# A change to a kernel

A Trainium2 kernel in raw Bass. Each change is traced through the code before it is run; then its result is given, and at the end why.

## The inputs

From the reference program:

~~~python
kernel_name = 'mk_prb_d1_jaxref_r8_82943a'
_drawn_inputs = setup_inputs
def setup_inputs(seed: int=0):
    np.random.seed(seed)
    _w = jnp.asarray
    def _L0_attn_setup():
        import jax, jax.numpy as jnp
        import numpy as np
        EPS_RMS = 1.1920929e-07
        def rms_norm(x):
            ms = jnp.mean(jnp.square(x), axis=-1, keepdims=True)
            return x * jax.lax.rsqrt(ms + EPS_RMS)
        def parallel_prefix_matmul(M):
            B, T = (M.shape[0], M.shape[1])
            T_pad = 1 << (T - 1).bit_length()
            if T_pad != T:
                eye = jnp.broadcast_to(jnp.eye(2, dtype=M.dtype), (B, T_pad - T, M.shape[2], 2, 2))
                M = jnp.concatenate([M, eye], axis=1)
            S = M
            stride = 1
            while stride < T_pad:
                prod = jnp.matmul(S[:, stride:], S[:, :T_pad - stride])
                S = jnp.concatenate([S[:, :stride], prod], axis=1)
                stride *= 2
            return S[:, :T]
        key = jax.random.key(seed)
        k1, k2, k3, k4 = jax.random.split(key, 4)
        B, T, D, k = (4, 256, 128, 32)
        x = jax.random.normal(k1, (B, T, D), dtype=jnp.float32)
        W_m = jax.random.normal(k2, (k * 4, D), dtype=jnp.float32) / np.sqrt(D)
        v_vec = jax.random.normal(k3, (k, 2, 1), dtype=jnp.float32) * 0.02
        W_proj = jax.random.normal(k4, (D, k * 2), dtype=jnp.float32) / np.sqrt(k * 2)
        out_scale = jnp.ones((D,), dtype=jnp.float32)
        return {'x': x, 'W_m': W_m, 'v_vec': v_vec, 'W_proj': W_proj, 'out_scale': out_scale}
    _L0_attn_in = _L0_attn_setup()
    def _L0_ffn_setup():
        import jax, jax.numpy as jnp
        import numpy as np
        N_EMBD = 128
        N_STATE = 512
        key = jax.random.key(seed)
        k_x, k_w1, k_b1, k_w2, k_b2 = jax.random.split(key, 5)
        x = jax.random.normal(k_x, (4, 256, N_EMBD), dtype=jnp.float32)
        w1 = jax.random.normal(k_w1, (N_EMBD, N_STATE), dtype=jnp.float32) * (1.0 / np.sqrt(N_EMBD))
        b1 = jax.random.normal(k_b1, (N_STATE,), dtype=jnp.float32) * 0.02
        w2 = jax.random.normal(k_w2, (N_STATE, N_EMBD), dtype=jnp.float32) * (1.0 / np.sqrt(N_STATE))
        b2 = jax.random.normal(k_b2, (N_EMBD,), dtype=jnp.float32) * 0.02
        return {'x': x, 'w1': w1, 'b1': b1, 'w2': w2, 'b2': b2}
    _L0_ffn_in = _L0_ffn_setup()
    _d = {'L0_attn_x': _L0_attn_in['x'], 'L0_attn_W_m': _L0_attn_in['W_m'], 'L0_attn_v_vec': _L0_attn_in['v_vec'], 'L0_attn_W_proj': _L0_attn_in['W_proj'], 'L0_attn_out_scale': _L0_attn_in['out_scale'], 'L0_ffn_w1': _L0_ffn_in['w1'], 'L0_ffn_b1': _L0_ffn_in['b1'], 'L0_ffn_w2': _L0_ffn_in['w2'], 'L0_ffn_b2': _L0_ffn_in['b2']}
    _x0 = _d['L0_attn_x']
    _d['L0_attn_x'] = jax.random.normal(jax.random.fold_in(jax.random.key(seed), 1), (16, 256, 128), dtype=_x0.dtype)
    del _x0
    return _d
def setup_inputs(seed=0):
    import zlib
    import numpy as np
    out = dict(_drawn_inputs(seed))
    spreads = {'L0_attn_out_scale': (1.0, 0.6)}
    factors = {'L0_attn_W_m': 8.0,
     'L0_attn_v_vec': 8.0,
     'L0_attn_W_proj': 8.0,
     'L0_ffn_b1': 8.0,
     'L0_ffn_b2': 5.83}
    for name, (base, spread) in spreads.items():
        noise = np.random.default_rng([zlib.crc32(name.encode()), seed]).standard_normal(out[name].shape)
        drawn = base * np.exp(spread * noise) if base else spread * noise
        out[name] = jnp.asarray(drawn.astype(out[name].dtype))
    for name, factor in factors.items():
        out[name] = (out[name] * factor).astype(out[name].dtype)
    return out
~~~

## The kernel

This version passes the check below. Lines that stand in the diff are not repeated here, as marked.

~~~python
# ... lines 1 to 3 stand in the diff
F32 = mybir.dt.float32
F32R = mybir.dt.float32r
ALU = mybir.AluOpType
ACT = mybir.ActivationFunctionType
LN_EPS = 1e-5
RMS_EPS = 1.1920929e-07
NORM_FLOOR = 1e-6
RSQRT_MAGIC = float(0x5F1FFFF9)
RSQRT_A, RSQRT_B = 0.703952253, 0.703952253 * 2.38924456
RSQRT_C = 1.5 + 3e-7
WARM_UP = 12
def block_kernel(nc, x, W_m, v_vec, W_proj, out_scale, w1, b1, w2, b2, out):
    B, T, D = x.shape
    K = v_vec.shape[0]
    NH = w1.shape[1]
    P = 128
    G = P // K
    NB = B // G
    NT = T // P
    NJ = NB * NT
    HC = NH // P
    IJ = 4
    CH = G * P
    L = 8
    S = T // L
    CT = P // L
    assert (P, G, NJ, D, NT) == (128, 4, 8, 128, 2) and K * G == P and S == 32
    x_v = x.rearrange("(g b) (h p) d -> b h p g d", g=G, p=P)
    out_v = out.rearrange("(g b) (h p) d -> b h p g d", g=G, p=P)
    ctx = ExitStack()
    with ctx:
        def sb(name, shape, dt=F32):
            return ctx.enter_context(nc.sbuf_tensor(name, shape, dt))
        def sem(name):
            return ctx.enter_context(nc.semaphore(name))
        ident = sb("ident", [P, P])
        wmT = sb("wmT", [P, IJ * K])
        w1_sb = sb("w1_sb", [P, NH])
        w1_hi = sb("w1_hi", [P, NH], F32R)
        w1_lo = sb("w1_lo", [P, NH], F32R)
# ... lines 44 to 52 stand in the diff
        stats = sb("stats", [P, NJ, G, 6])
        mv = sb("mv", [P, NJ, G, 2])
        sd = sb("sd", [P, NJ, G])
        rstd = sb("rstd", [P, NJ, G])
        nmr = sb("nmr", [P, NJ, G])
        ms_a = sb("ms_a", [P, NJ, G])
        ms_b = sb("ms_b", [P, NJ, G])
        floor = sb("floor", [P, NJ, G])
        xT = sb("xT", [P, 4, CH])
        xT_hi = sb("xT_hi", [P, 4, CH], F32R)
        xT_lo = sb("xT_lo", [P, 4, CH], F32R)
        sq = sb("sq", [P, 2, G, IJ, K])
# ... lines 65 to 70 stand in the diff
        rb = sb("rb", [P, 2 * G, K])
        winv = sb("winv", [P, 2, G, K])
        Mn = sb("Mn", [P, 2, IJ, G, K])
        MT = sb("MT", [P, NB, L, IJ, S])
        ST = sb("ST", [P, NB, L, 2, 2, S])
        PR = sb("PR", [P, 2, 2, 2, 2, 2, S])
        CP = sb("CP", [P, 2, 2, 2, 2, S // 2])
        SEG2 = sb("SEG2", [P, 2, 2, 2, S // 2])
        SEG4 = sb("SEG4", [P, 2, 2, 2, S // 4])
        SEG8 = sb("SEG8", [P, 2, 2, 2, S // 8])
# ... lines 81 to 97 stand in the diff
        m_done, sq_ready = sem("m_done"), sem("sq_ready")
        nsq_step, nsq_ready, rsqrt_step = sem("nsq_step"), sem("nsq_ready"), sem("rsqrt_step")
        winv_ready, mn_ready = sem("winv_ready"), sem("mn_ready")
        mt_done, mt_ready = sem("mt_done"), sem("mt_ready")
        prod_ready, state_ready = sem("prod_ready"), sem("state_ready")
        seg_step, h_ready = sem("seg_step"), sem("h_ready")
        f1_done, gelu_ready = sem("f1_done"), sem("gelu_ready")
# ... lines 105 to 117 stand in the diff
                sp.dma_start(x_sb[:, j], x_v[j // NT, j % NT]).then_inc(x_loaded[j], 16)
                if j == 1:
# ... lines 120 to 136 stand in the diff
            nc.gpsimd.memset(ident[:, :], 0.0).then_inc(zeroed, 1)
            pool.wait_ge(zeroed, 1)
# ... lines 139 to 173 stand in the diff
                act.wait_ge(mv_ready, p + 1)
                js = slice(2 * p, 2 * p + 2)
                nc.scalar.activation(sd[:, js], mv[:, js, :, 1], ACT.Sqrt, bias=LN_EPS).then_inc(sd_ready, 1)
            def take_xT(j):
# ... lines 178 to 183 stand in the diff
                nc.scalar.copy(xT_hi[:, j % 4], ps[T_BANK[j % 2]][:, :]).then_inc(hi_ready, 1)
            def squares(j):
                act.wait_ge(m_done, j + 1)
                if j >= 2:
# ... lines 188 to 194 stand in the diff
                last.then_inc(xn_ready, 1)
            def take_MT(j):
                lane = (j % NT) * CT
                act.wait_ge(mt_done, j + 1)
                src = ps[M_BANK[j % 2]][:, :].rearrange("p (a c l) -> p a l c", a=IJ, l=L)
                dst = MT[:, j // NT, :, :, lane:lane + CT].rearrange("p l a c -> p a l c")
                nc.scalar.copy(dst, src).then_inc(mt_ready, 1)
            def gelus(j, blocks=range(HC)):
                for c in blocks:
                    act.wait_ge(f1_done, HC * j + c + 1)
                    nc.scalar.activation(g_sb[:, c, j], ps[F_BANK[c % 2]][:, :], ACT.Gelu,
                                         bias=b1_sb[:, c:c + 1]).then_inc(gelu_ready, 1)
            std_dev(0)
            normalise_x(1)
# ... lines 209 to 245 stand in the diff
            def matrices(j):
                pe.wait_ge(xT_ready, j + 1)
                if j == 0:
                    pe.wait_ge(wm_loaded, 16)
                if j >= 2:
                    pe.wait_ge(mt_ready, j - 1)
                for g in range(G):
                    mm = nc.tensor.matmul(ps[M_BANK[j % 2]][:, g * P:(g + 1) * P], xT[:, j % 4, g * P:(g + 1) * P],
                                          wmT[:, :], start=True, stop=True)
                mm.then_inc(m_done, 1)
            def transpose_M(j):
                pe.wait_ge(mn_ready, j + 1)
                for a in range(IJ):
                    mm = nc.tensor.transpose(ps[M_BANK[j % 2]][:, a * P:(a + 1) * P], Mn[:, j % 2, a], ident[:, :])
                mm.then_inc(mt_done, 1)
            def ffn_in(j, blocks=range(HC)):
                if j == 0:
                    pe.wait_ge(w1_ready, 1)
                pe.wait_ge(hi_ready, j + 1)
                for c in blocks:
                    if HC * j + c >= 2:
                        pe.wait_ge(gelu_ready, HC * j + c - 1)
                    bank, cols = ps[F_BANK[c % 2]], slice(c * P, (c + 1) * P)
                    nc.tensor.matmul(bank[:, :], w1_hi[:, cols], xT_hi[:, j % 4], start=True, stop=False)
                    nc.tensor.matmul(bank[:, :], w1_lo[:, cols], xT_hi[:, j % 4], start=False, stop=False)
                    if c == 0:
                        pe.wait_ge(lo_ready, j + 1)
                    nc.tensor.matmul(bank[:, :], w1_hi[:, cols], xT_lo[:, j % 4], start=False,
                                     stop=True).then_inc(f1_done, 1)
            def ffn_out(j):
                bank = ps[O_BANK[j]]
                if j == 0:
                    pe.wait_ge(w2_loaded, 16)
                pe.wait_ge(gelu_ready, HC * (j + 1))
# ... lines 280 to 286 stand in the diff
                for g in range(G):
                    for c in range(HC):
# ... lines 289 to 301 stand in the diff
                nc.tensor.matmul(ps[F_BANK[0]][:, 0:P], ident[:, :], ident[:, :], start=True, stop=True)
            transpose_x(0)
# ... lines 304 to 351 stand in the diff
                nc.vector.reciprocal(rstd[:, js], sd[:, js]).then_inc(rstd_ready, 1)
                dve.wait_ge(rstd_ready, p + 1)
                nc.vector.scalar_tensor_tensor(nmr[:, js], mv[:, js, :, 0], -1.0, rstd[:, js],
                                               ALU.mult, ALU.mult).then_inc(nmr_ready, 1)
            def normalise_x(j):
# ... lines 357 to 369 stand in the diff
                nc.vector.tensor_tensor(sq2[:, :, :, :], s4[:, :, 0:2], s4[:, :, 2:4], ALU.add).then_inc(nsq_step, 1)
                tick()
                dve.wait_ge(nsq_step, 2 * p + 1)
# ... lines 373 to 405 stand in the diff
                    if j >= 2:
                        dve.wait_ge(mt_done, j - 1)
                    src = ps[M_BANK[j % 2]][:, :].rearrange("p (g a k) -> p a g k", g=G, a=IJ)
# ... lines 409 to 418 stand in the diff
                    done = counted("seg", seg_step, nc.vector.tensor_tensor(
                        tmp[:, k, :, :, 0:n], later[:, k].unsqueeze(1).broadcast_to([P, 2, 2, n]),
                        earlier[:, :, k].unsqueeze(2).broadcast_to([P, 2, 2, n]), ALU.mult))
                    yield
                dve.wait_ge(seg_step, done)
                done = counted("seg", seg_step, nc.vector.tensor_tensor(dst, tmp[:, 0, :, :, 0:n],
                                                                        tmp[:, 1, :, :, 0:n], ALU.add))
                yield
                dve.wait_ge(seg_step, done)
            def carry(dst, tmp, mat, vec):
                n = dst.shape[-1]
                done = counted("seg", seg_step, nc.vector.tensor_tensor(
                    tmp[:, :, :, 0:n], mat, vec.unsqueeze(2).broadcast_to([P, 2, 2, n]), ALU.mult))
                yield
                dve.wait_ge(seg_step, done)
                done = counted("seg", seg_step, nc.vector.tensor_tensor(dst, tmp[:, 0, :, 0:n], tmp[:, 1, :, 0:n],
                                                                        ALU.add))
                yield
                dve.wait_ge(seg_step, done)
            def scan(b):
                dve.wait_ge(mt_ready, NT * (b + 1))
                state = counted("state", state_ready, nc.vector.tensor_copy(
                    ST[:, b, 0], MT[:, b, 0].rearrange("p (i c) s -> p c i s", i=2)))
                yield
                for l in range(1, L):
                    pr = PR[:, b % 2, l % 2]
                    m = MT[:, b, l].rearrange("p (i k) s -> p i (k s)", i=2)
                    st = ST[:, b, l - 1].rearrange("p c k s -> p c (k s)")
                    dve.wait_ge(state_ready, state)
                    prod = counted("prod", prod_ready, nc.vector.tensor_tensor(
                        pr.rearrange("p i c k s -> p i c (k s)"), m.unsqueeze(2).broadcast_to([P, 2, 2, 2 * S]),
                        st.unsqueeze(1).broadcast_to([P, 2, 2, 2 * S]), ALU.mult))
                    yield
                    dve.wait_ge(prod_ready, prod)
                    state = counted("state", state_ready, nc.vector.tensor_tensor(
                        ST[:, b, l].rearrange("p c i s -> p i c s"), pr[:, :, :, 0], pr[:, :, :, 1], ALU.add))
                    yield
                tot, hs = ST[:, b, L - 1], HS[:, b]
                s2, s4, s8, cp, hp = SEG2[:, b % 2], SEG4[:, b % 2], SEG8[:, b % 2], CP[:, b % 2], HP[:, b % 2]
                dve.wait_ge(state_ready, state)
                yield from compose(s2, cp, tot[:, :, :, 1::2], tot[:, :, :, 0::2])
                yield from compose(s4, cp, s2[:, :, :, 1::2], s2[:, :, :, 0::2])
                yield from compose(s8, cp, s4[:, :, :, 1::2], s4[:, :, :, 0::2])
                if b == 0:
                    dve.wait_ge(hs_ready, 1)
                for q in range(S // 8 - 1):
                    yield from carry(hs[:, :, 8 * q + 8:8 * q + 9], hp, s8[:, :, :, q:q + 1],
                                     hs[:, :, 8 * q:8 * q + 1])
                yield from carry(hs[:, :, 4::8], hp, s4[:, :, :, 0::2], hs[:, :, 0::8])
                yield from carry(hs[:, :, 2::4], hp, s2[:, :, :, 0::2], hs[:, :, 0::4])
                yield from carry(hs[:, :, 1::2], hp, tot[:, :, :, 0::2], hs[:, :, 0::2])
                lp = MT[:, b].rearrange("p l a s -> p (l a s)").rearrange("p (c l r s) -> p c l r s", c=2, l=L, r=2)
                for c in range(2):
                    done = counted("seg", seg_step, nc.vector.tensor_tensor(
                        lp[:, c], ST[:, b, :, c],
                        hs[:, c].unsqueeze(1).unsqueeze(1).broadcast_to([P, L, 2, S]), ALU.mult))
                    yield
                dve.wait_ge(seg_step, done)
                nc.vector.tensor_tensor(h[:, b].rearrange("p i (c l) -> p l i c", l=L), lp[:, 0], lp[:, 1],
                                        ALU.add).then_inc(h_ready, 1)
                yield
            def output(j):
                dve.wait_ge(y_done, j + 1)
# ... lines 482 to 535 stand in the diff
_OUTS = [((16, 256, 128), 'float32')]
def kernel(**inputs):
    import numpy as _np
    import concourse.bacc as _bacc
    from concourse import mybir as _mybir
    from concourse.bass_utils import run_bass_kernel_spmd as _run
    nc = _bacc.Bacc("TRN2", target_bir_lowering=False, num_devices=1)
    laid = dict(inputs)
    laid['L0_attn_W_m'] = _np.asarray(inputs['L0_attn_W_m']).reshape(32, 4, 128).transpose(2, 1, 0).reshape(128, 128)
    laid['L0_attn_W_proj'] = _np.asarray(inputs['L0_attn_W_proj']).reshape(128, 32, 2).transpose(1, 2, 0)
    laid['L0_ffn_b1'] = _np.asarray(inputs['L0_ffn_b1']).reshape(4, 128).T
    arrays, args = {}, []
    for name in _INS:
        a = _np.ascontiguousarray(laid[name])
        arrays[f"in_{name}_dram"] = a
        args.append(nc.dram_tensor(f"in_{name}_dram", a.shape, _mybir.dt.from_np(a.dtype), kind="ExternalInput").ap())
    for i, (shape, dtype) in enumerate(_OUTS):
        dt = _mybir.dt.from_np(_np.dtype(dtype))
        args.append(nc.dram_tensor(f"out_{i}_dram", shape, dt, kind="ExternalOutput").ap())
    block_kernel(nc, *args)
    r = _run(nc, [arrays], core_ids=[0])
    got = tuple(r.results[0][f"out_{i}_dram"] for i in range(len(_OUTS)))
    return got[0]
~~~

## The check

Each version is built for the chip and then run in the instruction-level simulator with its race detector on. The run must end, and the outputs must be finite and agree with the reference within bounds. A version can fail by a data race, a semaphore race, a deadlock, NaN or inf, wrong values, a read of memory that it has not written, or a refusal by the build. The simulator fills memory that was never written with NaN and refuses most reads of bytes that still belong to an earlier tile.

## Change 1, to the kernel above

~~~diff
--- before.py
+++ after.py
@@ -1,3 +1,4 @@
+import itertools
 from contextlib import ExitStack
 import concourse.bass as bass
 from concourse import mybir
@@ -44,9 +45,9 @@
         w2_sb = sb("w2_sb", [P, HC, D])
         b1_sb = sb("b1_sb", [P, HC])
         b2_sb = sb("b2_sb", [P, D])
-        wp_rep = sb("wp_rep", [P, 2, D])
+        wp_rep = sb("wp_rep", [P, D])
         osc_sb = sb("osc_sb", [P, D])
-        wp_bd = sb("wp_bd", [P, 2, G * D])
+        wp_bd = sb("wp_bd", [P, 2, D])
         v_sb = sb("v_sb", [P, 2])
         x_sb = sb("x_sb", [P, NJ, G, D])
         xn = sb("xn", [P, NJ, G, D])
@@ -65,6 +66,8 @@
         sq2 = sb("sq2", [P, 2 * G, 2, K])
         nsq0 = sb("nsq0", [P, 2 * G, K])
         nsq = sb("nsq", [P, 2 * G, K])
+        vv = sb("vv", [P, 2, 4 * G])
+        lv = sb("lv", [P, 4, 4 * G])
         ry = sb("ry", [P, 2 * G, K])
         ry1 = sb("ry1", [P, 2 * G, K])
         ra = sb("ra", [P, 2 * G, K])
@@ -81,17 +84,18 @@
         HP = sb("HP", [P, 2, 2, 2, S // 2])
         HS = sb("HS", [P, NB, 2, S])
         h = sb("h", [P, NB, 2, T])
+        hr = sb("hr", [P, NB, 2, T])
         g_sb = sb("g_sb", [P, HC, NJ, CH])
         ps = [ctx.enter_context(nc.psum_tensor(f"bank{i}", [P, CH], F32)) for i in range(8)]
         T_BANK, M_BANK, F_BANK, O_BANK = (0, 1), (2, 3), (4, 5), (6, 7, 6, 7, 0, 1, 2, 3)
         x_loaded = [sem(f"x_loaded{j}") for j in range(NJ)]
         wm_loaded, w1_loaded, w2_loaded = sem("wm_loaded"), sem("w1_loaded"), sem("w2_loaded")
-        b_loaded, wp_loaded, v_loaded = sem("b_loaded"), sem("wp_loaded"), sem("v_loaded")
+        b1_loaded, b2_loaded, wp_loaded, v_loaded = sem("b1_loaded"), sem("b2_loaded"), sem("wp_loaded"), sem("v_loaded")
         out_stored = sem("out_stored")
         zeroed, ident_ready = sem("zeroed"), sem("ident_ready")
         bn_done, mv_ready, sd_ready = sem("bn_done"), sem("mv_ready"), sem("sd_ready")
         rstd_ready, nmr_ready, xn_ready = sem("rstd_ready"), sem("nmr_ready"), sem("xn_ready")
-        xn0_ready = sem("xn0_ready")
+        xn_dve_ready = sem("xn_dve_ready")
         ms_step, floor_ready, resid_ready = sem("ms_step"), sem("floor_ready"), sem("resid_ready")
         resid_half = sem("resid_half")
         xT_done, xT_ready, hi_ready, lo_ready = sem("xT_done"), sem("xT_ready"), sem("hi_ready"), sem("lo_ready")
@@ -105,13 +109,15 @@
         y_done, y_ready = sem("y_done"), sem("y_ready")
         w1hi_ready, w1_ready = sem("w1hi_ready"), sem("w1_ready")
         bd_zeroed, bd_ready = sem("bd_zeroed"), sem("bd_ready")
-        hs_ready = sem("hs_ready")
+        hs_ready, hr_ready = sem("hs_ready"), [sem(f"hr_ready{b}") for b in range(NB)]
+        var_ready = sem("var_ready")
+        DVE_XN, ACT_XN = (0, 2, 3), (1, 4, 5, 6, 7)
         block = ctx.enter_context(nc.Block())
         def wait_xn(eng, j):
-            if j == 0:
-                eng.wait_ge(xn0_ready, 1)
+            if j in DVE_XN:
+                eng.wait_ge(xn_dve_ready, DVE_XN.index(j) + 1)
             else:
-                eng.wait_ge(xn_ready, j)
+                eng.wait_ge(xn_ready, ACT_XN.index(j) + 1)
         @block.sync
         def _(sp):
             for j in range(NJ):
@@ -120,17 +126,34 @@
                     sp.dma_start(wmT[:, :], W_m).then_inc(wm_loaded, 16)
                     sp.dma_start(w1_sb[:, :], w1).then_inc(w1_loaded, 16)
                 if j == 3:
-                    sp.dma_start(b1_sb[:, :], b1).then_inc(b_loaded, 16)
-            sp.dma_start(b2_sb[:, :], b2.rearrange("(a d) -> a d", a=1).broadcast_to([P, D])).then_inc(b_loaded, 16)
+                    sp.dma_start(b1_sb[:, :], b1).then_inc(b1_loaded, 16)
+            sp.dma_start(b2_sb[:, :], b2.rearrange("(a d) -> a d", a=1).broadcast_to([P, D])).then_inc(b2_loaded, 16)
             sp.dma_start(w2_sb[:, :, :], w2.rearrange("(c p) e -> p c e", p=P)).then_inc(w2_loaded, 16)
             sp.dma_start(osc_sb[:, :], out_scale.rearrange("(a d) -> a d", a=1).broadcast_to([P, D])
                          ).then_inc(wp_loaded, 16)
             for g in range(G):
-                sp.dma_start(wp_rep[g * K:(g + 1) * K, :, :], W_proj).then_inc(wp_loaded, 16)
+                i, q = g // 2, g % 2
+                sp.dma_start(wp_rep[g * K:(g + 1) * K, :], W_proj[:, i]).then_inc(wp_loaded, 16)
                 sp.dma_start(v_sb[g * K:(g + 1) * K, :], v_vec.rearrange("k i a -> k (i a)")).then_inc(v_loaded, 16)
-            for j in range(NJ):
+            def remap_h(b):
+                sp.wait_ge(h_ready, b + 1)
+                for g2 in range(2):
+                    for i in range(2):
+                        sp.dma_start(hr[64 * i:64 * i + 64, b, g2], h[64 * g2:64 * g2 + 64, b, i]
+                                     ).then_inc(hr_ready[b], 16)
+            def store(j):
                 sp.wait_ge(y_ready, j + 1)
                 sp.dma_start(out_v[j // NT, j % NT], x_sb[:, j]).then_inc(out_stored, 16)
+            remap_h(0)
+            remap_h(1)
+            store(0)
+            store(1)
+            remap_h(2)
+            store(2)
+            store(3)
+            remap_h(3)
+            for j in range(4, NJ):
+                store(j)
             sp.wait_ge(out_stored, 16 * NJ)
         @block.gpsimd
         def _(pool):
@@ -139,35 +162,67 @@
             nc.gpsimd.affine_select(out=ident[:, :], in_=ident[:, :], compare_op=ALU.not_equal, fill=1.0, base=0,
                                     pattern=[[-1, P]], channel_multiplier=1).then_inc(ident_ready, 1)
             nc.gpsimd.memset(wp_bd[:, :, :], 0.0).then_inc(bd_zeroed, 1)
-            for p in range(NB):
-                js = slice(2 * p, 2 * p + 2)
+            def floors(p, n, step):
+                js = slice(2 * p, 2 * (p + n))
                 pool.wait_ge(rstd_ready, p + 1)
                 nc.gpsimd.tensor_tensor(ms_a[:, js], mv[:, js, :, 1], rstd[:, js], ALU.mult).then_inc(ms_step, 1)
-                pool.wait_ge(ms_step, 2 * p + 1)
+                pool.wait_ge(ms_step, 2 * step + 1)
                 nc.gpsimd.tensor_tensor(ms_b[:, js], ms_a[:, js], rstd[:, js], ALU.mult).then_inc(ms_step, 1)
-                pool.wait_ge(ms_step, 2 * p + 2)
+                pool.wait_ge(ms_step, 2 * step + 2)
                 nc.gpsimd.tensor_scalar(floor[:, js], ms_b[:, js], NORM_FLOOR * NORM_FLOOR,
                                         RMS_EPS * NORM_FLOOR * NORM_FLOOR, ALU.mult, ALU.add).then_inc(floor_ready, 1)
-                for j in (2 * p, 2 * p + 1):
-                    wait_xn(pool, j)
-                    nc.gpsimd.tensor_tensor(x_sb[:, j], x_sb[:, j], xn[:, j], ALU.add).then_inc(resid_half, 1)
-            pool.wait_ge(bd_zeroed, 1)
-            pool.wait_ge(wp_loaded, 16 * (1 + G))
-            for g in range(G):
-                rows = slice(g * K, (g + 1) * K)
-                if g == 0:
-                    pool.wait_ge(resid_half, NJ)
-                else:
-                    pool.wait_ge(bd_ready, g)
-                nc.gpsimd.tensor_tensor(wp_bd[rows, :, g * D:(g + 1) * D], wp_rep[rows, :, :],
-                                        osc_sb[rows, :].unsqueeze(1).broadcast_to([K, 2, D]),
-                                        ALU.mult).then_inc(bd_ready, 1)
-            pool.wait_ge(bd_ready, G)
-            pool.wait_ge(b_loaded, 32)
-            for j in range(NJ):
+            def low_part(j):
+                pool.wait_ge(xT_ready, j + 1)
+                pool.wait_ge(hi_ready, j + 1)
+                if j >= 4:
+                    pool.wait_ge(f1_done, HC * (j - 3))
+                nc.gpsimd.tensor_tensor(xT_lo[:, j % 4], xT[:, j % 4], xT_hi[:, j % 4].bitcast(F32),
+                                        ALU.subtract).then_inc(lo_ready, 1)
+            def residual(j):
+                wait_xn(pool, j)
+                nc.gpsimd.tensor_tensor(x_sb[:, j], x_sb[:, j], xn[:, j], ALU.add).then_inc(resid_half, 1)
+            def add_b2(j):
                 pool.wait_ge(resid_half, j + 1)
                 nc.gpsimd.tensor_tensor(x_sb[:, j], x_sb[:, j], b2_sb[:, :].unsqueeze(1).broadcast_to([P, G, D]),
                                         ALU.add).then_inc(resid_ready, 1)
+            pool.wait_ge(w1_loaded, 16)
+            nc.gpsimd.tensor_copy(w1_hi[:, :], w1_sb[:, :]).then_inc(w1hi_ready, 1)
+            pool.wait_ge(w1hi_ready, 1)
+            nc.gpsimd.tensor_tensor(w1_lo[:, :], w1_sb[:, :], w1_hi[:, :].bitcast(F32),
+                                    ALU.subtract).then_inc(w1_ready, 1)
+            floors(0, 1, 0)
+            low_part(0)
+            low_part(1)
+            floors(1, 1, 1)
+            low_part(2)
+            low_part(3)
+            residual(0)
+            residual(1)
+            floors(2, 2, 2)
+            pool.wait_ge(bd_zeroed, 1)
+            pool.wait_ge(wp_loaded, 16 * (1 + G))
+            for r in range(G):
+                rows = slice(r * K, (r + 1) * K)
+                if r == 0:
+                    pool.wait_ge(resid_half, 2)
+                else:
+                    pool.wait_ge(bd_ready, r)
+                nc.gpsimd.tensor_tensor(wp_bd[rows, r % 2], wp_rep[rows, :], osc_sb[rows, :],
+                                        ALU.mult).then_inc(bd_ready, 1)
+            pool.wait_ge(bd_ready, G)
+            low_part(4)
+            low_part(5)
+            pool.wait_ge(b2_loaded, 16)
+            for j in range(2):
+                add_b2(j)
+            residual(2)
+            residual(3)
+            low_part(6)
+            low_part(7)
+            for j in range(4, NJ):
+                residual(j)
+            for j in range(2, NJ):
+                add_b2(j)
         @block.scalar
         def _(act):
             def std_dev(p):
@@ -178,6 +233,7 @@
                 act.wait_ge(xT_done, j + 1)
                 if j >= 4:
                     act.wait_ge(m_done, j - 3)
+                    act.wait_ge(lo_ready, j - 3)
                 nc.scalar.copy(xT[:, j % 4], ps[T_BANK[j % 2]][:, :]).then_inc(xT_ready, 1)
                 if j >= 4:
                     act.wait_ge(f1_done, HC * (j - 3))
@@ -188,7 +244,7 @@
                     act.wait_ge(nsq_step, 2 * (j // 2) - 1)
                 nc.scalar.activation(sq[:, j % 2], ps[M_BANK[j % 2]][:, :], ACT.Square).then_inc(sq_ready, 1)
             def normalise_x(j):
-                act.wait_ge(nmr_ready, j // 2 + 1)
+                act.wait_ge(nmr_ready, min(j // 2, 2) + 1)
                 for g in range(G):
                     last = nc.scalar.activation(xn[:, j, g], x_sb[:, j, g], ACT.Identity, bias=nmr[:, j, g:g + 1],
                                                 scale=rstd[:, j, g:g + 1])
@@ -209,37 +265,52 @@
             take_xT(0)
             std_dev(1)
             take_xT(1)
-            normalise_x(2)
-            std_dev(2)
             squares(0)
             squares(1)
-            std_dev(3)
-            normalise_x(3)
+            act.wait_ge(b1_loaded, 16)
+            gelus(0, (0, 1))
             take_xT(2)
             take_xT(3)
-            act.wait_ge(b_loaded, 32)
-            for p in range(NB):
-                gelus(2 * p)
-                take_MT(2 * p)
-                take_MT(2 * p + 1)
-                gelus(2 * p + 1, (0, 1))
-                if p + 1 < NB:
-                    squares(2 * p + 2)
-                    squares(2 * p + 3)
-                if p + 2 < NB:
-                    normalise_x(2 * p + 4)
-                gelus(2 * p + 1, (2, 3))
-                if p + 2 < NB:
-                    normalise_x(2 * p + 5)
-                    take_xT(2 * p + 4)
-                    take_xT(2 * p + 5)
+            gelus(0, (2, 3))
+            gelus(1)
+            take_MT(0)
+            take_MT(1)
+            normalise_x(4)
+            gelus(2, (0, 1))
+            squares(2)
+            squares(3)
+            gelus(2, (2, 3))
+            normalise_x(5)
+            take_xT(4)
+            take_xT(5)
+            gelus(3)
+            take_MT(2)
+            take_MT(3)
+            normalise_x(6)
+            gelus(4, (0, 1))
+            squares(4)
+            squares(5)
+            gelus(4, (2, 3))
+            normalise_x(7)
+            take_xT(6)
+            take_xT(7)
+            gelus(5)
+            take_MT(4)
+            take_MT(5)
+            gelus(6, (0, 1))
+            squares(6)
+            squares(7)
+            gelus(6, (2, 3))
+            gelus(7)
+            take_MT(6)
+            take_MT(7)
         @block.tensor
         def _(pe):
             def transpose_x(j):
                 wait_xn(pe, j)
                 if j >= 2:
+                    pe.wait_ge(xT_ready, j - 1)
                     pe.wait_ge(hi_ready, j - 1)
-                    pe.wait_ge(lo_ready, j - 1)
                 for g in range(G):
                     mm = nc.tensor.transpose(ps[T_BANK[j % 2]][:, g * P:(g + 1) * P], xn[:, j, g, :], ident[:, :])
                 mm.then_inc(xT_done, 1)
@@ -280,7 +351,7 @@
                 if j in (2, 3):
                     pe.wait_ge(y_ready, j - 1)
                 if j in (4, 5):
-                    pe.wait_ge(lo_ready, NJ)
+                    pe.wait_ge(xT_ready, NJ)
                     pe.wait_ge(hi_ready, NJ)
                 if j in (6, 7):
                     pe.wait_ge(mt_ready, NJ)
@@ -289,13 +360,13 @@
                         nc.tensor.matmul(bank[:, g * D:(g + 1) * D], g_sb[:, c, j, g * P:(g + 1) * P], w2_sb[:, c],
                                          start=(g == 0 and c == 0), stop=False, skip_group_check=True)
             def project(j):
-                pe.wait_ge(h_ready, j // NT + 1)
+                pe.wait_ge(hr_ready[j // NT], 16 * 4)
                 if j == 0:
                     pe.wait_ge(bd_ready, G)
                 bank, tok = ps[O_BANK[j]], slice((j % NT) * P, (j % NT + 1) * P)
-                for i in range(2):
-                    mm = nc.tensor.matmul(bank[:, :], h[:, j // NT, i, tok], wp_bd[:, i],
-                                          start=False, stop=(i == 1), skip_group_check=True)
+                for g2 in range(2):
+                    mm = nc.tensor.matmul(bank[:, g2 * 2 * D:(g2 + 1) * 2 * D], hr[:, j // NT, g2, tok],
+                                          wp_bd[:, :, :], start=False, stop=(g2 == 1), skip_group_check=True)
                 mm.then_inc(y_done, 1)
             pe.wait_ge(ident_ready, 1)
             for _ in range(WARM_UP):
@@ -304,48 +375,76 @@
             transpose_x(1)
             matrices(0)
             matrices(1)
+            ffn_in(0, (0, 1))
             transpose_x(2)
             transpose_x(3)
-            for p in range(NB):
-                ffn_in(2 * p)
-                transpose_M(2 * p)
-                transpose_M(2 * p + 1)
-                ffn_in(2 * p + 1, (0, 1))
-                if p + 1 < NB:
-                    matrices(2 * p + 2)
-                    matrices(2 * p + 3)
-                ffn_in(2 * p + 1, (2, 3))
-                if p + 2 < NB:
-                    transpose_x(2 * p + 4)
-                    transpose_x(2 * p + 5)
-                if p == 1:
-                    ffn_out(0)
-                    ffn_out(1)
-                if p == 2:
-                    project(0)
-                    project(1)
-                    ffn_out(2)
+            ffn_in(0, (2, 3))
+            ffn_in(1)
+            transpose_M(0)
+            transpose_M(1)
+            ffn_in(2, (0, 1))
+            matrices(2)
+            matrices(3)
+            ffn_in(2, (2, 3))
+            ffn_out(0)
+            transpose_x(4)
+            transpose_x(5)
+            ffn_in(3)
+            transpose_M(2)
+            transpose_M(3)
+            ffn_in(4, (0, 1))
+            matrices(4)
+            matrices(5)
+            ffn_in(4, (2, 3))
+            ffn_out(1)
+            transpose_x(6)
+            transpose_x(7)
+            project(0)
+            project(1)
+            ffn_in(5)
+            transpose_M(4)
+            transpose_M(5)
+            ffn_in(6, (0, 1))
+            matrices(6)
+            matrices(7)
+            ffn_in(6, (2, 3))
+            ffn_out(2)
             ffn_out(3)
             project(2)
             project(3)
-            for j in range(4, NJ):
-                ffn_out(j)
-            for j in range(4, NJ):
-                project(j)
+            ffn_in(7)
+            transpose_M(6)
+            transpose_M(7)
+            ffn_out(4)
+            ffn_out(5)
+            project(4)
+            project(5)
+            ffn_out(6)
+            ffn_out(7)
+            project(6)
+            project(7)
         @block.vector
         def _(dve):
-            steps = {"seg": 0, "prod": 0, "state": 0}
-            def moments(p, tick):
+            steps = {"seg": 0, "prod": 0, "state": 0, "rsqrt": 0}
+            def counted(name, sem, ins):
+                ins.then_inc(sem, 1)
+                steps[name] += 1
+                return steps[name]
+            def nothing():
+                pass
+            def moments(p):
                 for j in (2 * p, 2 * p + 1):
                     dve.wait_ge(x_loaded[j], 16)
                     for g in range(G):
                         nc.vector.bn_stats(stats[:, j, g], x_sb[:, j, g]).then_inc(bn_done, 1)
-                        tick()
+                        yield
                 for j in (2 * p, 2 * p + 1):
                     for g in range(G):
                         dve.wait_ge(bn_done, G * j + g + 1)
                         last = nc.vector.bn_aggr(mv[:, j, g], stats[:, j, g])
-                last.then_inc(mv_ready, 1)
+                        if (j, g) == (2 * p + 1, G - 1):
+                            last.then_inc(mv_ready, 1)
+                        yield
             def layernorm_scale(p):
                 js = slice(2 * p, 2 * p + 2)
                 dve.wait_ge(sd_ready, p + 1)
@@ -357,13 +456,7 @@
                 for g in range(G):
                     last = nc.vector.tensor_scalar(xn[:, j, g], x_sb[:, j, g], rstd[:, j, g:g + 1],
                                                    nmr[:, j, g:g + 1], ALU.mult, ALU.add)
-                last.then_inc(xn0_ready, 1)
-            def low_part(j):
-                dve.wait_ge(hi_ready, j + 1)
-                if j >= 4:
-                    dve.wait_ge(f1_done, HC * (j - 3))
-                nc.vector.tensor_tensor(xT_lo[:, j % 4], ps[T_BANK[j % 2]][:, :],
-                                        xT_hi[:, j % 4].bitcast(F32), ALU.subtract).then_inc(lo_ready, 1)
+                last.then_inc(xn_dve_ready, 1)
             def squared_norms(p, tick):
                 s4 = sq[:, :, :, :, :].rearrange("p j g a k -> p (j g) a k")
                 dve.wait_ge(sq_ready, 2 * p + 2)
@@ -373,33 +466,46 @@
                 nc.vector.tensor_tensor(nsq0[:, :, :], sq2[:, :, 0], sq2[:, :, 1], ALU.add).then_inc(nsq_step, 1)
                 tick()
                 dve.wait_ge(nsq_step, 2 * p + 2)
-                dve.wait_ge(floor_ready, p + 1)
+                dve.wait_ge(floor_ready, min(p, 2) + 1)
                 fl = floor[:, 2 * p:2 * p + 2].rearrange("p j g -> p (j g)").unsqueeze(2).broadcast_to([P, 2 * G, K])
                 nc.vector.tensor_tensor(nsq[:, :, :], nsq0[:, :, :], fl, ALU.max).then_inc(nsq_ready, 1)
                 tick()
+            def rsqrt(src, out, y0, y1, t0, t1, tick):
+                n = counted("rsqrt", rsqrt_step, nc.vector.tensor_scalar(
+                    y0.bitcast(mybir.dt.int32), src.bitcast(mybir.dt.int32), -0.5, RSQRT_MAGIC, ALU.mult, ALU.add))
+                tick()
+                for y, nxt, a, b in ((y0, y1, RSQRT_A, RSQRT_B), (y1, out, 0.5, RSQRT_C)):
+                    dve.wait_ge(rsqrt_step, n)
+                    n = counted("rsqrt", rsqrt_step,
+                                nc.vector.scalar_tensor_tensor(t0, y, -a, y, ALU.mult, ALU.mult))
+                    tick()
+                    dve.wait_ge(rsqrt_step, n)
+                    n = counted("rsqrt", rsqrt_step, nc.vector.tensor_tensor(t1, t0, src, ALU.mult))
+                    tick()
+                    dve.wait_ge(rsqrt_step, n)
+                    last = nc.vector.scalar_tensor_tensor(nxt, t1, b, y, ALU.add, ALU.mult)
+                    if nxt is y1:
+                        n = counted("rsqrt", rsqrt_step, last)
+                        tick()
+                return last
             def inverse_norms(p, tick):
                 dve.wait_ge(nsq_ready, p + 1)
-                nc.vector.tensor_scalar(ry[:, :, :].bitcast(mybir.dt.int32), nsq[:, :, :].bitcast(mybir.dt.int32),
-                                        -0.5, RSQRT_MAGIC, ALU.mult, ALU.add).then_inc(rsqrt_step, 1)
-                tick()
-                n = 6 * p + 1
-                out2 = winv[:, :, :, :].rearrange("p j g k -> p (j g) k")
-                for y, nxt, a, b in ((ry, ry1[:, :, :], RSQRT_A, RSQRT_B), (ry1, out2, 0.5, RSQRT_C)):
-                    dve.wait_ge(rsqrt_step, n)
-                    nc.vector.scalar_tensor_tensor(ra[:, :, :], y[:, :, :], -a, y[:, :, :], ALU.mult,
-                                                   ALU.mult).then_inc(rsqrt_step, 1)
-                    tick()
-                    dve.wait_ge(rsqrt_step, n + 1)
-                    nc.vector.tensor_tensor(rb[:, :, :], ra[:, :, :], nsq[:, :, :], ALU.mult).then_inc(rsqrt_step, 1)
-                    tick()
-                    dve.wait_ge(rsqrt_step, n + 2)
-                    last = nc.vector.scalar_tensor_tensor(nxt, rb[:, :, :], b, y[:, :, :], ALU.add, ALU.mult)
-                    if y is ry:
-                        last.then_inc(rsqrt_step, 1)
-                    else:
-                        last.then_inc(winv_ready, 1)
-                    tick()
-                    n += 3
+                rsqrt(nsq[:, :, :], winv[:, :, :, :].rearrange("p j g k -> p (j g) k"), ry[:, :, :], ry1[:, :, :],
+                      ra[:, :, :], rb[:, :, :], tick).then_inc(winv_ready, 1)
+                tick()
+            def late_scales(tick):
+                js = slice(4, NJ)
+                nc.vector.tensor_scalar(vv[:, 0], mv[:, js, :, 1].rearrange("p j g -> p (j g)"), LN_EPS, None,
+                                        ALU.add).then_inc(var_ready, 1)
+                tick()
+                dve.wait_ge(var_ready, 1)
+                rsqrt(vv[:, 0], rstd[:, js].rearrange("p j g -> p (j g)"), lv[:, 0], lv[:, 1], lv[:, 2], lv[:, 3],
+                      tick).then_inc(rstd_ready, 1)
+                tick()
+                dve.wait_ge(rstd_ready, 3)
+                nc.vector.scalar_tensor_tensor(nmr[:, js], mv[:, js, :, 0], -1.0, rstd[:, js],
+                                               ALU.mult, ALU.mult).then_inc(nmr_ready, 1)
+                tick()
             def normalise_M(p, tick):
                 dve.wait_ge(winv_ready, p + 1)
                 for j in (2 * p, 2 * p + 1):
@@ -409,10 +515,6 @@
                     w = winv[:, j % 2].unsqueeze(1).broadcast_to([P, IJ, G, K])
                     nc.vector.tensor_tensor(Mn[:, j % 2], src, w, ALU.mult).then_inc(mn_ready, 1)
                     tick()
-            def counted(name, sem, ins):
-                ins.then_inc(sem, 1)
-                steps[name] += 1
-                return steps[name]
             def compose(dst, tmp, later, earlier):
                 n = dst.shape[-1]
                 for k in range(2):
@@ -482,54 +584,47 @@
                 dve.wait_ge(resid_ready, j + 1)
                 nc.vector.tensor_tensor(x_sb[:, j].rearrange("p g d -> p (g d)"), ps[O_BANK[j]][:, :],
                                         x_sb[:, j].rearrange("p g d -> p (g d)"), ALU.add).then_inc(y_ready, 1)
-            def nothing():
+            for _ in moments(0):
                 pass
-            moments(0, nothing)
             layernorm_scale(0)
             dve.wait_ge(nmr_ready, 1)
             normalise_x(0)
-            moments(1, nothing)
+            for _ in moments(1):
+                pass
             layernorm_scale(1)
-            dve.wait_ge(w1_loaded, 16)
-            nc.vector.tensor_copy(w1_hi[:, :], w1_sb[:, :]).then_inc(w1hi_ready, 1)
-            low_part(0)
-            low_part(1)
-            dve.wait_ge(w1hi_ready, 1)
-            nc.vector.tensor_tensor(w1_lo[:, :], w1_sb[:, :], w1_hi[:, :].bitcast(F32),
-                                    ALU.subtract).then_inc(w1_ready, 1)
-            moments(2, nothing)
-            layernorm_scale(2)
-            moments(3, nothing)
-            layernorm_scale(3)
+            dve.wait_ge(nmr_ready, 2)
+            normalise_x(2)
+            normalise_x(3)
+            late = itertools.chain(moments(2), moments(3))
+            def tick():
+                next(late, None)
+                next(late, None)
+            squared_norms(0, tick)
+            inverse_norms(0, tick)
+            normalise_M(0, nothing)
+            for _ in late:
+                pass
+            dve.wait_ge(mv_ready, NB)
+            late_scales(nothing)
             dve.wait_ge(v_loaded, 16 * G)
             nc.vector.tensor_copy(HS[:, :, :, 0], v_sb[:, :].unsqueeze(1).broadcast_to([P, NB, 2])).then_inc(hs_ready, 1)
-            squared_norms(0, nothing)
-            inverse_norms(0, nothing)
-            normalise_M(0, nothing)
-            low_part(2)
-            low_part(3)
             for p in range(NB - 1):
                 scan_p = scan(p)
                 def tick():
                     next(scan_p, None)
-                tick()
+                for _ in range(6):
+                    tick()
                 squared_norms(p + 1, tick)
                 inverse_norms(p + 1, tick)
                 normalise_M(p + 1, tick)
-                if p + 2 < NB:
-                    low_part(2 * p + 4)
-                    tick()
-                    low_part(2 * p + 5)
-                    tick()
-                    for _ in scan_p:
-                        pass
-                    if p >= 1:
-                        output(2 * p - 2)
-                        output(2 * p - 1)
-            scan_last = scan(NB - 1)
-            for _ in scan_last:
-                next(scan_p, None)
-            for j in range(2, NJ):
+                for _ in scan_p:
+                    pass
+                if p >= 1:
+                    output(2 * p - 2)
+                    output(2 * p - 1)
+            for _ in scan(NB - 1):
+                pass
+            for j in range(4, NJ):
                 output(j)
 _INS = ['L0_attn_x', 'L0_attn_W_m', 'L0_attn_v_vec', 'L0_attn_W_proj', 'L0_attn_out_scale',
         'L0_ffn_w1', 'L0_ffn_b1', 'L0_ffn_w2', 'L0_ffn_b2']
~~~

### Trace

1. The diff in order.
 - `itertools` is imported. `wp_rep` becomes [P, D] and `wp_bd` [P, 2, D]. `vv`, `lv` and `hr` are new in SBUF.
 - `b_loaded` is split into `b1_loaded` and `b2_loaded`; `xn_dve_ready`, `var_ready` and `hr_ready[4]` are new; `wait_xn` uses index tables.
 - SP: W_proj is loaded by half; `remap_h` and `store` are interleaved.
 - Pool: takes `w1_hi`, `w1_lo` and `low_part`; `floors`, `residual`, `add_b2` and the `wp_bd` fill are reordered.
 - Act: `take_xT` gains a `lo_ready` wait, `normalise_x` uses min(j // 2, 2), and the order is unrolled.
 - PE: `transpose_x` waits on `xT_ready`, `project` reads `hr`, and the order is unrolled.
 - DVE: moments is a generator, rsqrt is shared, `late_scales` is new, and each scan finishes inside its own trip.

2. Space, bytes per partition. Constants through `v_sb`, w1 copies included: 11800. `x_sb` and `xn` 32768, giving 44568. Statistics 1792, giving 46360. Three xT buffers 24576, giving 70936. `sq` 4096, `sq2` 2048, seven 1024-byte norm buffers 7168, `vv` and `lv` 384, giving 84632. `Mn` 4096, `MT` and `ST` 32768, `PR` 4096, `CP` 1024, SEG 896, `HP` 512, `HS` 1024, giving 129048. `h` and `hr` 16384, `g_sb` 65536, giving 210968. The Trainium skill's SBUF page gives about 208 KiB usable, about 212,800 bytes, so about 1,800 remain. It fits, with little slack for small constants.

3. Is the projection still the same sum? The remap puts h[64*g2+32*q+k, b, i] at hr[64*i+32*q+k, b, g2]. `wp_rep` row block r holds `W_proj[:, r // 2]`, so i = r//2 and q = r%2. `wp_bd[rows, r % 2]` is nonzero only in column half q. The output goes to columns g2*256 + q*128 = (2*g2+q)*128, the column block of group g. For g=3, i=1: g2=1, q=1, source partitions 96..127, hr partitions 96..127, `wp_bd` r=3 half 1, columns 384..511. It matches, and the contraction covers both i. The three-dimensional moving operand has 256 elements, equal to the output width.

4. Accumulation bits: `ffn_out` starts only at g=0, c=0, which clears the whole bank, and its matmuls then set all 512 columns. Both halves of `project` use start=False and add. Only the second half has stop; the PSUM page of the Trainium skill says last_mm has no observable effect, and the group check is skipped here.

5. Who writes `hr` before it is read? DVE's last scan add increments `h_ready`; SP waits b+1, then four DMAs add 16 each to `hr_ready[b]`, and PE waits for 64, the full total of four disjoint copies. No other batch increments that semaphore, so no partial total can meet the wait. `wp_loaded` is likewise awaited at 80, its full total, and `b1_loaded` and `b2_loaded` at 16.

6. Does the move of `low_part` to Pool open a hazard? Pool cannot touch PSUM; it now reads `xT` and `xT_hi`, both in SBUF, after `xT_ready` and `hi_ready` j+1. For j=4, Act overwrites `xT[:, 0]` only after `m_done` 1 and `lo_ready` 1, and `xT_hi` additionally after `f1_done` 4. Pool writes `xT_lo[:, 0]` after `f1_done` 4. For j=7 the values are `m_done` 4, `lo_ready` 4 and `f1_done` 16. T_BANK reuse needs only the two Act copies finished, and `transpose_x(4)` waits for both at 3. `ffn_out(4)` waits for both at 8. Closed on both sides.

7. w1: Pool waits `w1_loaded`, writes `w1_hi`, waits `w1hi_ready`, then writes `w1_lo` and increments `w1_ready`. PE's first `ffn_in` waits on it. Pool writes both rounded-format outputs from SBUF operands.

8. Norm scales. `floors` raises `ms_step` to 2, 4 and 6, and its waits 1/2, 3/4 and 5/6 match. `floors(2, 2, 2)` waits `rstd_ready` 3, given once by `late_scales` for tiles 4..7. DVE asks `floor_ready` 1, 2, 3, 3. Act asks `nmr_ready` 3 for tiles 4..7. In rsqrt, `nxt is y1` holds by object on the first round, so six counted steps with a dependent wait each remain, less the final one, which the caller signals. `vv[:, 0]` is written, then `var_ready` waited. `mv` for tiles 4..7 is complete at `mv_ready` 4. mv's j and g strides 8 and 2 merge. The seed and two refinements are those of the passing norm path.

9. x and xn: DVE produces 0, 2, 3 (counts 1, 2, 3); Act produces 1, 4, 5, 6, 7 (counts 1..5). The tables agree with emission order. `residual(j)` waits the matching count, so the normaliser has finished reading `x_sb[:, j]`. `residual` runs 0..7 in order, so `resid_half` j+1 is exact for `add_b2(j)`, and `resid_ready` rises in j order.

10. Can the start deadlock? `take_xT(0)` needs xn0 from DVE, which comes before `moments(1)`; `std_dev(1)` follows and releases `layernorm_scale(1)`. `squared_norms(0)` needs squares 0 and 1, which need matrices 0 and 1, and `floors(0)`, which follows only w1 work. PE's `ffn_in(0, (0, 1))` needs Pool's `low_part(0)`; its next blocks need `gelu_ready` 1 and 2, given by Act before `take_xT(2)`. `transpose_M(0)` needs `normalise_M(0)`, whose ticks wait only on x loads.

11. Middle trip. `scan(0)` waits `mt_ready` 2, from Act after `gelus(1)`. PE matrices 2, 3 need `mt_ready` 1, 2. `squares(2)` needs `nsq_step` 1. DVE then finishes `scan(0)`, and SP remaps batch 0. At p=1 DVE needs `sq_ready` 6: matrices 4, 5 precede `project(0)` on PE. `output(0)` needs `project(0)`, which follows `transpose_x(7)`; its xn comes from Act after `gelus(4, (2, 3))`, already fed by PE. SP passes `remap_h(1)` because `h_ready` 2 precedes `output(0)`. Pool's `add_b2(0)` follows `low_part(5)`, which needs only `take_xT(5)`. No cycle.

12. Last trip. `ffn_out(2)` and `ffn_out(3)` need `y_ready` 1 and 2, given at p=1. At p=2 the remap of batch 2 precedes `store(2)`, and outputs 2, 3 need projects 2, 3, placed before `ffn_in(7)`. `remap_h(3)` waits after `store(3)`, reachable through those outputs. `scan(3)` needs `mt_ready` 8, from `take_MT(7)` after `gelus(7)`. `ffn_out(6)` waits the same count, so banks 2 and 3 have been drained; `project(6)` then awaits batch 3. All queues end.

13. Scan scratch: `PR`, `CP` and `HP` are indexed by b % 2, and each scan is now exhausted before the next starts. Mn slot reuse keeps its `mt_done` waits.

14. Forecast: the riskiest new access is Act's overwrite of `xT[:, j % 4]` while Pool may still read it, closed by `act.wait_ge(lo_ready, j - 3)`. The h remap is closed by the full count of 64. Remaining doubt lies in the margin of about 1,800 bytes and builder acceptance of Pool's rounded-format writes. No fault is shown by the printed lines; a pass is expected.

Verdict before the run: it passes the check (chance of passing: 87 in 100).

### Result

The version passed the check.

## Why change 1 passed

A near version failed with a semaphore race:

~~~text
SemaphoreRace: Activation (I-235) waits for semaphore $111 b_loaded >= 16, which can be met by SP (I-58) (incremented it to 16) and also by SP (I-63) (incremented it to 32): on hardware the wait may pass after either.
~~~

From that version to this one:

~~~diff
--- before.py
+++ after.py
@@ -91,5 +91,5 @@
         x_loaded = [sem(f"x_loaded{j}") for j in range(NJ)]
         wm_loaded, w1_loaded, w2_loaded = sem("wm_loaded"), sem("w1_loaded"), sem("w2_loaded")
-        b_loaded, wp_loaded, v_loaded = sem("b_loaded"), sem("wp_loaded"), sem("v_loaded")
+        b1_loaded, b2_loaded, wp_loaded, v_loaded = sem("b1_loaded"), sem("b2_loaded"), sem("wp_loaded"), sem("v_loaded")
         out_stored = sem("out_stored")
         zeroed, ident_ready = sem("zeroed"), sem("ident_ready")
@@ -127,6 +127,6 @@
                     sp.dma_start(w1_sb[:, :], w1).then_inc(w1_loaded, 16)
                 if j == 3:
-                    sp.dma_start(b1_sb[:, :], b1).then_inc(b_loaded, 16)
-            sp.dma_start(b2_sb[:, :], b2.rearrange("(a d) -> a d", a=1).broadcast_to([P, D])).then_inc(b_loaded, 16)
+                    sp.dma_start(b1_sb[:, :], b1).then_inc(b1_loaded, 16)
+            sp.dma_start(b2_sb[:, :], b2.rearrange("(a d) -> a d", a=1).broadcast_to([P, D])).then_inc(b2_loaded, 16)
             sp.dma_start(w2_sb[:, :, :], w2.rearrange("(c p) e -> p c e", p=P)).then_inc(w2_loaded, 16)
             sp.dma_start(osc_sb[:, :], out_scale.rearrange("(a d) -> a d", a=1).broadcast_to([P, D])
@@ -213,5 +213,5 @@
             low_part(4)
             low_part(5)
-            pool.wait_ge(b_loaded, 32)
+            pool.wait_ge(b2_loaded, 16)
             for j in range(2):
                 add_b2(j)
@@ -268,5 +268,5 @@
             squares(0)
             squares(1)
-            act.wait_ge(b_loaded, 16)
+            act.wait_ge(b1_loaded, 16)
             gelus(0, (0, 1))
             take_xT(2)
~~~

The weakest place is the first Gelu's bias. This version calls `gelus(0, (0, 1))` right after `squares(1)`, and Act's wait before it must prove that `b1_sb` has landed.

It holds because b1's DMA alone increments `b1_loaded`, and Act has `act.wait_ge(b1_loaded, 16)`, that semaphore's whole total.

In the near version the DMAs of b1 and b2 both incremented `b_loaded`, and Act waited for 16 of a possible 32. The message names this: the wait "can be met by SP (I-58) (incremented it to 16) and also by SP (I-63) (incremented it to 32)". I-58 is likely b1's DMA and I-63 b2's.

The rule comes from the message, and the Trainium skill's DMA page gives the reason. Up to 16 engines finish independently, so with two DMAs in flight on one semaphore the later one's early increments can fill the count. Act could then read part of `b1_sb` before it lands. Wrong output on a chip from this is not run.

The kernel before the change also shared `b_loaded`, but Act waited there for 32, which needs every increment of both DMAs.

The trace in hindsight. The forecast was right. Step 5 decided it: `b1_loaded` and `b2_loaded` are each awaited at their full 16.
- Step 8, "six counted steps" "less the final one": six are counted, and the final operation is a seventh; the seed has no `rsqrt_step` wait.
- Step 10, "follows only w1 work": the `ident` and `wp_bd` set-up also precedes it. "ticks wait only on x loads": they also wait on `bn_done`, and `normalise_M(0, nothing)` drives no tick.
- Step 11, "needs only take_xT(5)": `low_part(5)` also waits `f1_done` 8, which `hi_ready` 6 already implies.

The byte sum recounts to 210968. The pass settles, for build and simulator, that the tensors fit, and Pool's float32r writes.

To carry over. When a change moves a consumer earlier and lowers its wait on a semaphore shared by several DMAs, check that the awaited value is the full total of everything that can increment it by then, apart from increments ordered after the ones the wait counts, or that each DMA has its own semaphore.
